# Re-pipelining of the stand-alone feed-forward pass: shorter stage lags, a new issue order on every engine, and SiLU moved from GpSimd to VectorE with its 0.5 folded into the GELU scale

A Trainium2 kernel in raw Bass, reviewed for correctness before it was run.

## The reference

~~~python
import numpy as np
import jax
import jax.numpy as jnp
def _softmax(x, axis=-1):
    return jax.nn.softmax(x, axis=axis)
def _gelu(x):
    return jax.nn.gelu(x, approximate=True)
def _silu(x):
    return jax.nn.silu(x)
def _sigmoid(x):
    return jax.nn.sigmoid(x)
def _layernorm(x, axis=-1, eps=1e-05):
    m = jnp.mean(x, axis=axis, keepdims=True)
    v = jnp.var(x, axis=axis, keepdims=True)
    return (x - m) / jnp.sqrt(v + eps)
def _scatter_add(tgt, idx, src, axis=0):
    return tgt.at[idx].add(src)
def _segment_sum(src, seg, n):
    return jax.ops.segment_sum(src, seg, n)
kernel_name = 'mk_lm_tower_d1_tok_ids2048_r4_dfc9c4'
def setup_inputs(seed: int=0):
    np.random.seed(seed)
    _w = jnp.asarray
    def _rec_inputs():
        import jax
        import jax.numpy as jnp
        _rk = jax.random.key(seed)
        x = jax.random.randint(jax.random.fold_in(_rk, 1), (4, 1024), 0, 127990, jnp.int32)
        return x
    x = _rec_inputs()
    def _L0_tok_setup():
        import jax, jax.numpy as jnp
        import numpy as np
        VOCAB = 32000
        EMBED = 512
        N_TRAIN = 64
        BATCH, SEQ = (4, 1024)
        key = jax.random.key(seed)
        k1, k2, k3, k4 = jax.random.split(key, 4)
        x = jax.random.randint(k1, (BATCH, SEQ), 0, VOCAB, dtype=jnp.int64 if jax.config.jax_enable_x64 else jnp.int32)
        W = jax.random.normal(k2, (VOCAB, EMBED), dtype=jnp.float32)
        delta_values = jax.random.normal(k3, (N_TRAIN * EMBED,), dtype=jnp.float32)
        token_indices = jnp.sort(jax.random.randint(k4, (N_TRAIN,), 0, VOCAB, dtype=jnp.int32))
        return {'x': x, 'W': W, 'delta_values': delta_values, 'token_indices': token_indices}
    _L0_tok_all = _L0_tok_setup()
    _L0_tok_in = {k: v for k, v in _L0_tok_all.items() if k in ('W', 'delta_values', 'token_indices')}
    del _L0_tok_all
    def _L0_attn_setup():
        import jax, jax.numpy as jnp
        import numpy as np
        HIDDEN = 512
        NUM_HEADS = 32
        NUM_KV_HEADS = 8
        HEAD_DIM = HIDDEN // NUM_HEADS
        key = jax.random.key(seed)
        ks = jax.random.split(key, 5)
        s = 0.02
        x = jax.random.normal(ks[0], (2, 512, HIDDEN), dtype=jnp.float32)
        Wq = jax.random.normal(ks[1], (HIDDEN, NUM_HEADS * HEAD_DIM), dtype=jnp.float32) * s
        Wk = jax.random.normal(ks[2], (HIDDEN, NUM_KV_HEADS * HEAD_DIM), dtype=jnp.float32) * s
        Wv = jax.random.normal(ks[3], (HIDDEN, NUM_KV_HEADS * HEAD_DIM), dtype=jnp.float32) * s
        Wo = jax.random.normal(ks[4], (NUM_HEADS * HEAD_DIM, HIDDEN), dtype=jnp.float32) * s
        return {'x': x, 'Wq': Wq, 'Wk': Wk, 'Wv': Wv, 'Wo': Wo}
    _L0_attn_all = _L0_attn_setup()
    _L0_attn_in = {k: v for k, v in _L0_attn_all.items() if k in ('Wq', 'Wk', 'Wv', 'Wo')}
    del _L0_attn_all
    def _L0_ffn_setup():
        import jax, jax.numpy as jnp
        import numpy as np
        EPS = 1e-05
        def rms_norm(x):
            return x * jax.lax.rsqrt(jnp.mean(x * x, axis=-1, keepdims=True) + EPS)
        def act_quant(x):
            scale = 127.0 / jnp.clip(jnp.max(jnp.abs(x), axis=-1, keepdims=True), 1e-05)
            q = jnp.clip(jnp.round(x * scale), -128.0, 127.0) / scale
            return x + jax.lax.stop_gradient(q - x)
        def weight_quant(w):
            scale = 1.0 / jnp.clip(jnp.mean(jnp.abs(w)), 1e-05)
            q = jnp.clip(jnp.round(w * scale), -1.0, 1.0) / scale
            return w + jax.lax.stop_gradient(q - w)
        def bitlinear158(x, w, b):
            xq = act_quant(rms_norm(x))
            wq = weight_quant(w)
            return jnp.einsum('bsd,od->bso', xq, wq) + b
        def layer_norm(x, g, b):
            mu = jnp.mean(x, axis=-1, keepdims=True)
            var = jnp.mean((x - mu) ** 2, axis=-1, keepdims=True)
            return (x - mu) * jax.lax.rsqrt(var + EPS) * g + b
        key = jax.random.key(seed)
        ks = jax.random.split(key, 3)
        d, inner = (512, 2048)
        x = jax.random.normal(ks[0], (4, 512, d), dtype=jnp.float32)
        w1 = jax.random.normal(ks[1], (inner, d), dtype=jnp.float32) * 0.02
        b1 = jnp.zeros((inner,), jnp.float32)
        ln_g = jnp.ones((inner,), jnp.float32)
        ln_b = jnp.zeros((inner,), jnp.float32)
        w2 = jax.random.normal(ks[2], (d, inner), dtype=jnp.float32) * 0.02
        b2 = jnp.zeros((d,), jnp.float32)
        return {'x': x, 'w1': w1, 'b1': b1, 'ln_g': ln_g, 'ln_b': ln_b, 'w2': w2, 'b2': b2}
    _L0_ffn_all = _L0_ffn_setup()
    _L0_ffn_in = {k: v for k, v in _L0_ffn_all.items() if k in ('w1', 'b1', 'ln_g', 'ln_b', 'w2', 'b2')}
    del _L0_ffn_all
    return {'x': x, 'L0_tok_W': _L0_tok_in['W'], 'L0_tok_delta_values': _L0_tok_in['delta_values'], 'L0_tok_token_indices': _L0_tok_in['token_indices'], 'L0_attn_Wq': _L0_attn_in['Wq'], 'L0_attn_Wk': _L0_attn_in['Wk'], 'L0_attn_Wv': _L0_attn_in['Wv'], 'L0_attn_Wo': _L0_attn_in['Wo'], 'L0_ffn_w1': _L0_ffn_in['w1'], 'L0_ffn_b1': _L0_ffn_in['b1'], 'L0_ffn_ln_g': _L0_ffn_in['ln_g'], 'L0_ffn_ln_b': _L0_ffn_in['ln_b'], 'L0_ffn_w2': _L0_ffn_in['w2'], 'L0_ffn_b2': _L0_ffn_in['b2']}
def reference(x, L0_tok_W, L0_tok_delta_values, L0_tok_token_indices, L0_attn_Wq, L0_attn_Wk, L0_attn_Wv, L0_attn_Wo, L0_ffn_w1, L0_ffn_b1, L0_ffn_ln_g, L0_ffn_ln_b, L0_ffn_w2, L0_ffn_b2):
    import jax
    import jax.numpy as jnp
    def _L0_tok_ref(x, W, delta_values, token_indices):
        import jax, jax.numpy as jnp
        import numpy as np
        VOCAB = 32000
        EMBED = 512
        N_TRAIN = 64
        BATCH, SEQ = (4, 1024)
        delta = delta_values.reshape(EMBED, N_TRAIN).T
        W_eff = W.at[token_indices].add(delta)
        return W_eff[x]
    def _L0_attn_ref(x, Wq, Wk, Wv, Wo):
        import jax, jax.numpy as jnp
        import numpy as np
        HIDDEN = 512
        NUM_HEADS = 32
        NUM_KV_HEADS = 8
        HEAD_DIM = HIDDEN // NUM_HEADS
        b, s, _ = x.shape
        q = (x @ Wq).reshape(b, s, NUM_HEADS, HEAD_DIM).transpose(0, 2, 1, 3)
        k = (x @ Wk).reshape(b, s, NUM_KV_HEADS, HEAD_DIM).transpose(0, 2, 1, 3)
        v = (x @ Wv).reshape(b, s, NUM_KV_HEADS, HEAD_DIM).transpose(0, 2, 1, 3)
        rep = NUM_HEADS // NUM_KV_HEADS
        k = jnp.repeat(k, rep, axis=1)
        v = jnp.repeat(v, rep, axis=1)
        scale = HEAD_DIM ** (-0.5)
        attn = jnp.einsum('bhqd,bhkd->bhqk', q, k) * scale
        attn = jax.nn.softmax(attn, axis=-1)
        out = jnp.einsum('bhqk,bhkd->bhqd', attn, v)
        out = out.transpose(0, 2, 1, 3).reshape(b, s, NUM_HEADS * HEAD_DIM)
        return out @ Wo
    def _L0_ffn_ref(x, w1, b1, ln_g, ln_b, w2, b2):
        import jax, jax.numpy as jnp
        import numpy as np
        EPS = 1e-05
        def rms_norm(x):
            return x * jax.lax.rsqrt(jnp.mean(x * x, axis=-1, keepdims=True) + EPS)
        def act_quant(x):
            scale = 127.0 / jnp.clip(jnp.max(jnp.abs(x), axis=-1, keepdims=True), 1e-05)
            q = jnp.clip(jnp.round(x * scale), -128.0, 127.0) / scale
            return x + jax.lax.stop_gradient(q - x)
        def weight_quant(w):
            scale = 1.0 / jnp.clip(jnp.mean(jnp.abs(w)), 1e-05)
            q = jnp.clip(jnp.round(w * scale), -1.0, 1.0) / scale
            return w + jax.lax.stop_gradient(q - w)
        def bitlinear158(x, w, b):
            xq = act_quant(rms_norm(x))
            wq = weight_quant(w)
            return jnp.einsum('bsd,od->bso', xq, wq) + b
        def layer_norm(x, g, b):
            mu = jnp.mean(x, axis=-1, keepdims=True)
            var = jnp.mean((x - mu) ** 2, axis=-1, keepdims=True)
            return (x - mu) * jax.lax.rsqrt(var + EPS) * g + b
        h = jax.nn.silu(bitlinear158(x, w1, b1))
        h = jax.nn.gelu(h, approximate=False)
        h = layer_norm(h, ln_g, ln_b)
        return bitlinear158(h, w2, b2)
    h = _L0_tok_ref(x, L0_tok_W, L0_tok_delta_values, L0_tok_token_indices)
    h = h + _L0_attn_ref(_layernorm(h, axis=-1), L0_attn_Wq, L0_attn_Wk, L0_attn_Wv, L0_attn_Wo)
    h = h + _L0_ffn_ref(_layernorm(h, axis=-1), L0_ffn_w1, L0_ffn_b1, L0_ffn_ln_g, L0_ffn_ln_b, L0_ffn_w2, L0_ffn_b2)
    return h
_drawn_inputs = setup_inputs
def setup_inputs(seed=0):
    import zlib
    import numpy as np
    out = dict(_drawn_inputs(seed))
    spreads = {'L0_ffn_b1': (0.0, 0.1),
     'L0_ffn_ln_g': (1.0, 0.2),
     'L0_ffn_ln_b': (0.0, 0.1),
     'L0_ffn_b2': (0.0, 0.1)}
    factors = {'L0_attn_Wq': 5.52, 'L0_attn_Wk': 4.837}
    for name, (base, spread) in spreads.items():
        noise = np.random.default_rng([zlib.crc32(name.encode()), seed]).standard_normal(out[name].shape)
        drawn = base * np.exp(spread * noise) if base else spread * noise
        out[name] = jnp.asarray(drawn.astype(out[name].dtype))
    for name, factor in factors.items():
        out[name] = (out[name] * factor).astype(out[name].dtype)
    return out
~~~

## The kernel before

This version passed the check below.

Parts that the change does not touch are left out, as marked.

~~~python
from contextlib import ExitStack
import concourse.bass as bass
from concourse import mybir
F32 = mybir.dt.float32
BF16 = mybir.dt.bfloat16
I32 = mybir.dt.int32
U32 = mybir.dt.uint32
ALU = mybir.AluOpType
ACT = mybir.ActivationFunctionType
AX = mybir.AxisListType.X
P = 128
BATCH, SEQ = 4, 1024
TOKENS = BATCH * SEQ
VOCAB, D = 32000, 512
N_TRAIN = 64
HEADS, KV_HEADS, HD = 32, 8, 16
REP = HEADS // KV_HEADS
INNER = 2048
EPS = 1e-5
ROUND = 1.5 * 2.0 ** 23
DC = D // P
TB = SEQ // P
NT = TOKENS // P
IC = INNER // P
HC = HEADS * HD // P
BANK = 512
QH = SEQ // BANK
UC = INNER // BANK
Q_PARTS = (0, 0, 0, 1, 1, 2)
K_PARTS = (0, 1, 2, 0, 1, 0)
PART_ROWS = len(Q_PARTS) * HD
MAX_ROWS = 2
SCORE_ROWS = PART_ROWS + MAX_ROWS
VW = 32
QK_SLOTS = 3
K_RUNS = ((0, 3), (3, 2), (5, 1))
QK_LOADS = (len(Q_PARTS) + len(K_RUNS)) * 16
SEG_ITEMS = TB * REP // 2
GROUP_ITEMS = QH * SEG_ITEMS
ITEMS = KV_HEADS * GROUP_ITEMS
# ... lines 41 to 73 left out
def semaphores(nc, stack):
    def sem(name):
        return stack.enter_context(nc.semaphore(name))
# ... lines 77 to 130 left out
    batch.f_h = [sem(f"h0_loaded{t}") for t in range(TB)]
    batch.wo = sem("wo_in_psum")
    batch.h1 = sem("h1_ready")
    batch.h1_b2 = sem("h1_plus_b2_ready")
# ... lines 135 to 147 left out
    batch.u = sem("u_ready")
    batch.tanh = sem("tanh_ready")
    batch.silu = sem("silu_ready")
    batch.gelu = sem("gelu_ready")
    batch.g_var = sem("g_variance_ready")
    batch.y = sem("y_ready")
# ... lines 154 to 167 left out
def set_up(nc, S, M, A):
    with ExitStack() as ctx:
        def sb(name, shape, dt=F32):
            return ctx.enter_context(nc.sbuf_tensor(name, shape, dt))
# ... lines 172 to 179 left out
        dl_r2 = sb("dl_r2", [P, D])
        stage = sb("stage", [P, DC * INNER])
        abs_part = sb("abs_part", [P, 16])
        abs_sum = sb("abs_sum", [P, 2])
# ... lines 184 to 187 left out
        def _(sp):
            sp.dma_start(rows_of_stage(stage, DC), rows_of(A.w1t)).then_inc(S.ffn_w[0], 16)
            sp.dma_start(xc_i[:], A.x_col).then_inc(S.small, 16)
            for half in range(2):
                rows = slice(half * N_TRAIN, (half + 1) * N_TRAIN)
                sp.dma_start(t_i[rows, :], A.tokens).then_inc(S.small, 16)
                sp.dma_start(dl[rows, :], A.delta_t).then_inc(S.small, 16)
            for dst, src in ((M.wq, A.wq), (M.wk, A.wk), (M.wv, A.wv), (M.wo, A.wo)):
                sp.dma_start(dst[:], rows_of(src)).then_inc(S.proj_w, 16)
            for dst, src in ((M.b1, A.b1), (M.ln_g, A.ln_g), (M.ln_b, A.ln_b), (M.b2, A.b2)):
                sp.dma_start(dst[:], src.partition_broadcast(P)).then_inc(S.proj_w, 16)
            sp.wait_ge(S.w1_read, 1)
            sp.dma_start(rows_of_stage(stage, IC), rows_of(A.w2t)).then_inc(S.ffn_w[1], 16)
            sp.wait_ge(S.proj_w, 8 * 16)
        @block.gpsimd
        def _(pool):
# ... lines 204 to 209 left out
            for w in range(2):
                pool.wait_ge(S.abs_sum, w + 1)
                pool.partition_all_reduce(abs_tot[:, w:w + 1], abs_sum[:, w:w + 1], P,
                                          bass.bass_isa.ReduceOp.add).then_inc(S.abs_tot, 1)
        @block.vector
        def _(dve):
# ... lines 216 to 223 left out
            link(dve.tensor_copy(xc_f[:], xc_i[:]))
            link(dve.tensor_scalar(xc_n[:], xc_f[:], 0.0, float(VOCAB), ALU.is_lt, ALU.mult))
            link(dve.tensor_tensor(xc_f[:], xc_f[:], xc_n[:], ALU.add))
            link(dve.tensor_scalar(xc_f[:], xc_f[:], 0.0, float(VOCAB - 1), ALU.max, ALU.min))
            link(dve.tensor_copy(M.idx_all[:], xc_f[:]))
            link(dve.tensor_copy(M.tok[:], t_i[:]))
            link(dve.tensor_scalar(t_n[:], M.tok[:], 0.0, float(VOCAB), ALU.is_lt, ALU.mult))
            link(dve.tensor_tensor(M.tok[:], M.tok[:], t_n[:], ALU.add))
            lower, upper = slice(0, N_TRAIN), slice(N_TRAIN, P)
            link(dve.tensor_copy(dl_bf[:], dl[:]))
# ... lines 234 to 240 left out
            for w, dst in enumerate((M.w1q, M.w2q)):
                dve.wait_ge(S.ffn_w[w], 16)
                link(dve.tensor_reduce(abs_part[:], stage[:].rearrange("p (c n) -> p c n", c=16), AX,
                                       ALU.add, apply_absolute_value=True))
                dve.tensor_reduce(abs_sum[:, w:w + 1], abs_part[:], AX, ALU.add).then_inc(S.abs_sum, 1)
                dve.wait_ge(S.abs_tot, w + 1)
                link(dve.tensor_scalar(M.w_mean[:, w:w + 1], abs_tot[:, w:w + 1], 1.0 / (D * INNER), 1e-5,
                                       ALU.mult, ALU.max))
                link(dve.reciprocal(w_scale[:, w:w + 1], M.w_mean[:, w:w + 1]))
                link(dve.tensor_scalar(M.w_dq[:, w:w + 1], M.w_mean[:, w:w + 1], 1.0 / 127.0, None, ALU.mult))
                link(dve.tensor_scalar(stage[:], stage[:], w_scale[:, w:w + 1], 1.0, ALU.mult, ALU.min))
                link(dve.tensor_scalar(stage[:], stage[:], -1.0, ROUND, ALU.max, ALU.add))
                last = dve.tensor_scalar(dst[:].rearrange("p c n -> p (c n)"), stage[:], ROUND, None,
                                         ALU.subtract)
                last.then_inc(S.w1_read, 1)
def rows_of_stage(stage, chunks):
    return stage[:].rearrange("p (c n) -> p c n", c=chunks)
def attention_memory(nc, ctx, S1, tag):
    T = Names()
    T.q6 = [ctx.enter_context(nc.sbuf_tensor(f"q6_{i}" + tag, [SCORE_ROWS, REP, SEQ], BF16)) for i in range(QK_SLOTS)]
    T.k6 = [ctx.enter_context(nc.sbuf_tensor(f"k6_{i}" + tag, [SCORE_ROWS, SEQ], BF16)) for i in range(QK_SLOTS)]
    T.half_max = ctx.enter_context(nc.sbuf_tensor("half_max" + tag, [P, 2, S1_BLOCKS], F32))
    T.neg_max = ctx.enter_context(nc.sbuf_tensor("neg_max" + tag, [P, REP * TB], F32))
    T.neg_max_bf = ctx.enter_context(nc.sbuf_tensor("neg_max_bf" + tag, [P, MAX_ROWS * REP * TB], BF16))
    T.max_rows = ctx.enter_context(nc.sbuf_tensor("max_rows" + tag, [MAX_ROWS * REP * TB, P], BF16))
    T.ps_s1 = ctx.enter_context(nc.psum_tensor("ps_s1" + tag, [P, 2, BANK], F32))
# ... lines 267 to 359 left out
def normalise_outputs(pool, S, M, g, n):
    pool.wait_ge(S.rec_ld, 16 * REP * (n + 1))
    if n >= 1:
        pool.wait_ge(S.at, 16 * REP * n)
    pool.tensor_tensor(M.on[:], M.o[:, g % 2, :], M.rec_rows[:], ALU.mult).then_inc(S.on, 1)
def reciprocals(dve, S, M, n):
    dve.wait_ge(S.sum_ld, 16 * (n + 1))
# ... lines 367 to 369 left out
def project(nc, S, M, A, T, b, tag, with_tail):
    with ExitStack() as ctx:
        def sb(name, shape, dt=F32):
            return ctx.enter_context(nc.sbuf_tensor(name + tag, shape, dt))
        def ps(name, shape, dt=F32):
            return ctx.enter_context(nc.psum_tensor(name + tag, shape, dt))
# ... lines 376 to 456 left out
        def _(dve):
# ... lines 458 to 463 left out
            link(dve.tensor_copy(x_f[:], x_i[:]))
            link(dve.tensor_scalar(x_n[:], x_f[:], 0.0, float(VOCAB), ALU.is_lt, ALU.mult))
            link(dve.tensor_tensor(x_f[:], x_f[:], x_n[:], ALU.add))
            link(dve.tensor_scalar(x_f[:], x_f[:], 0.0, float(VOCAB - 1), ALU.max, ALU.min))
            dve.tensor_scalar(hot[:], x_f[:], M.tok[:], None, ALU.is_equal).then_inc(S.hot, 1)
            def embed(t):
                dve.wait_ge(S.gather[t], b * 16 + 16)
                dve.wait_ge(S.delta, t + 1)
                dve.tensor_tensor(h[:, t, :], h[:, t, :], ps_d[:, t % 2, :], ALU.add).then_inc(S.h0, 1)
                dve.wait_ge(S.h0, t + 1)
                link(dve.bn_stats(stats[:, t, :], h[:, t, :]))
                link(dve.bn_aggr(mv[:, t, :], stats[:, t, :]))
                dve.tensor_scalar(veps[:, t:t + 1], mv[:, t, 1:2], EPS, None, ALU.add).then_inc(S.p_var, 1)
            def normalise(t):
                dve.wait_ge(S.p_rstd, t + 1)
                if t >= 2:
                    dve.wait_ge(S.x_tr, t - 1)
                dve.tensor_scalar(xn[:, t % 2, :], h[:, t, :], mv[:, t, 0:1], rstd[:, t:t + 1],
                                  ALU.subtract, ALU.mult).then_inc(S.p_norm, 1)
            def remainder(i):
                scale = HD ** -0.5 if qk_items[i][1] < HC else 1.0
                dve.wait_ge(S.qk_hi, i + 1)
                if i >= 2:
                    dve.wait_ge(S.qk_lo, i - 1)
                dve.scalar_tensor_tensor(out=r1[:, i % 2, :], in0=ps_q[:, i % 2, :], scalar=scale,
                                         in1=parts[:, i % 2, 0, :], op0=ALU.mult,
                                         op1=ALU.subtract).then_inc(S.qk_r1, 1)
            embed(0)
# ... lines 492 to 507 left out
        def _(act):
# ... lines 509 to 519 left out
            def split(i):
                scale = HD ** -0.5 if qk_items[i][1] < HC else 1.0
                act.wait_ge(S.qk_ps, i + 1)
                if i >= 2:
                    act.wait_ge(S.part_st[i % 2], i // 2 * 16)
                act.activation(parts[:, i % 2, 0, :], ps_q[:, i % 2, :], ACT.Copy, scale=scale).then_inc(S.qk_hi, 1)
                act.wait_ge(S.qk_r1, i + 1)
                act.activation(parts[:, i % 2, 1, :], r1[:, i % 2, :], ACT.Copy).then_inc(S.qk_mid, 1)
# ... lines 528 to 586 left out
def attend(nc, S, M, A, T, b, tag, with_ffn):
    with ExitStack() as ctx:
        def sb(name, shape, dt=F32):
            return ctx.enter_context(nc.sbuf_tensor(name + tag, shape, dt))
        def ps(name, shape, dt=F32):
            return ctx.enter_context(nc.psum_tensor(name + tag, shape, dt))
# ... lines 593 to 595 left out
        F = None
        earlier = 1 if with_ffn else 0
        if with_ffn:
            banks = ps("ffn_banks", [P, 1, BANK])
            order = [use[:3] for x in range(ITEMS) for use in ffn_uses_at(x) if use[3] == 0]
            F = ffn_memory(sb, banks, plan_banks(order, {kind: (0,) for kind in ("wo", "xt", "u", "yt", "f2")}),
# ... lines 602 to 606 left out
        def _(sp):
# ... lines 608 to 611 left out
            if with_ffn:
                ffn.load(0)
            for x in range(ITEMS):
                g, y = x // GROUP_ITEMS, x % GROUP_ITEMS
# ... lines 616 to 624 left out
                for t in beside(AT_LOAD, x):
                    ffn.load(t)
                for t in beside(AT_FINISH, x):
                    ffn.store(t)
                for _, kind, group, _ in T.at.get(x, ()):
                    if kind == "max":
# ... lines 631 to 635 left out
        def _(pool):
# ... lines 637 to 640 left out
            for x in range(ITEMS):
# ... lines 642 to 644 left out
                for t in beside(AT_STATS, x):
                    ffn.rstd_h1(t)
                for t in beside(AT_SQUARE_X2, x):
                    ffn.rms_x2(t)
                for t in beside(AT_NORM + 2, x):
                    ffn.add_b2(t)
                for t in beside(AT_SILU, x):
                    ffn.silu(t)
                for t in beside(AT_STATS_G + UC, x):
                    ffn.scale_g(t)
                for t in beside(AT_SQUARE_Y, x):
                    ffn.rms_y(t)
        @block.vector
        def _(dve):
# ... lines 659 to 666 left out
            for x in range(ITEMS):
# ... lines 668 to 671 left out
                for t in beside(AT_RESIDUAL, x):
                    ffn.residual(t)
                for t in beside(AT_STATS, x):
                    ffn.stats_h1(t)
                for t in beside(AT_NORM, x):
                    ffn.norm_x2(t)
                for t in beside(AT_NORM + 1, x):
                    ffn.max_x2(t)
                for t in beside(AT_QUANT_X, x):
                    ffn.scale_x2(t)
                for t in beside(AT_QUANT_X + 1, x):
                    ffn.quantise_x2(t)
                for c in range(UC):
                    for t in beside(AT_U + 2 * c + 1, x):
                        ffn.dequantise_u(t, c)
                    for t in beside(AT_STATS_G + c, x):
                        ffn.stats_g(t, c)
                    for t in beside(AT_MAX_Y + c, x):
                        ffn.max_y(t, c)
                for t in beside(AT_STATS_G + UC, x):
                    ffn.variance_g(t)
                for t in beside(AT_SCALE_Y, x):
                    ffn.scale_y(t)
                for t in beside(AT_QUANT_Y, x):
                    ffn.quantise_y(t)
                for t in beside(AT_FINISH, x):
                    ffn.finish(t)
        @block.scalar
        def _(act):
# ... lines 701 to 715 left out
            for x in range(ITEMS):
                exponentials(x)
                for t in beside(AT_SQUARE_X2, x):
                    ffn.square_x2(t)
                for t in beside(AT_XT + 1, x):
                    ffn.copy_xq_t(t)
                for t in beside(AT_TANH, x):
                    ffn.tanh(t)
                for t in beside(AT_GELU, x):
                    ffn.gelu(t)
                for t in beside(AT_SQUARE_Y, x):
                    ffn.square_y(t)
                for t in beside(AT_ROUND_Y, x):
                    ffn.round_y(t)
                for half in range(2):
                    for t in beside(AT_YT + 2 * half + 1, x):
                        ffn.copy_yq_t(t, half)
                if x >= SEG_ITEMS and x % SEG_ITEMS == 1:
                    outputs(x // SEG_ITEMS - 1)
# ... lines 735 to 775 left out
FFN_PERIOD = 26
AT_LOAD = -18
AT_WO = 0
AT_RESIDUAL = 7
AT_STATS = 8
AT_NORM = 10
AT_SQUARE_X2 = 11
AT_QUANT_X = 13
AT_XT = 16
AT_U = 18
AT_TANH = 26
AT_SILU = 27
AT_GELU = 31
AT_STATS_G = 35
AT_MAX_Y = 47
AT_SQUARE_Y = 47
AT_SCALE_Y = 51
AT_ROUND_Y = 52
AT_QUANT_Y = 54
AT_YT = 60
AT_F2 = 64
AT_FINISH = 67
FFN_SLOTS_BESIDE = dict(h1=4, at=2, x2=1, xq=1, u=2, yq=1)
FFN_SLOTS_ALONE = dict(h1=8, at=3, x2=3, xq=2, u=5, yq=2)
# ... lines 800 to 806 left out
def ffn_uses_at(x):
    pieces = []
    for t in range(TB):
        at = x - FFN_PERIOD * t
        if at - AT_WO in range(0, 2 * HC, 2):
            pieces.append(("wo", t, 0, (at - AT_WO) // 2))
        if at == AT_XT:
            pieces.append(("xt", t, 0, 0))
        if at - AT_U in range(0, 2 * UC, 2):
            pieces.append(("u", t, (at - AT_U) // 2, 0))
        if at - AT_YT in (0, 2):
            pieces.append(("yt", t, (at - AT_YT) // 2, 0))
        if at - AT_F2 in (0, 1):
            pieces.append(("f2", t, 0, at - AT_F2))
    return pieces
def plan_banks(order, rings):
# ... lines 823 to 829 left out
def read_of(S, use):
    kind, t, n = use
    return {"wo": (S.h1, t + 1), "xt": (S.xq_t, t + 1), "u": (S.u, t * UC + n + 1),
            "yt": (S.yq_t, 2 * t + n + 1), "f2": (S.f_o, t + 1)}[kind]
def ffn_memory(sb, banks, plan, slots):
    F = Names()
# ... lines 836 to 842 left out
    F.u = sb("u", [P, slots["u"], INNER])
    F.th = sb("th", [P, INNER])
    F.yq = sb("yq", [P, slots["yq"], INNER], BF16)
    F.yq_t = sb("yq_t", [P, slots["yq"], INNER], BF16)
# ... lines 847 to 861 left out
def ffn_sync(sp, S, A, F, first_token):
    steps = Names()
    def load(t):
        hs, ats = F.slots["h1"], F.slots["at"]
        if t >= hs:
            sp.wait_ge(S.f_o, t - hs + 1)
        sp.dma_start(F.h1[:, t % hs, :], A.h_dram[bass.ds(first_token + t * P, P), :]).then_inc(S.f_h[t], 16)
        if t >= ats:
            sp.wait_ge(S.wo, t - ats + 1)
        sp.dma_start(F.at[:, t % ats], A.attn_dram[:, bass.ds(first_token + t * P, P)].rearrange(
            "(c p) t -> p c t", p=P)).then_inc(S.f_h[t], 16)
    def store(t):
        sp.wait_ge(S.f_o, t + 1)
        sp.dma_start(A.out[bass.ds(first_token + t * P, P), :], F.fo[:, t % 2, :]).then_inc(S.out_st[t % 4], 16)
    def wait_stores():
        for i in range(4):
            sp.wait_ge(S.out_st[i], TB // 4 * 16)
    steps.load, steps.store, steps.wait_stores = load, store, wait_stores
    return steps
def ffn_gpsimd(pool, S, M, F):
    steps = Names()
    n = [0]
    def link(ins):
        n[0] += 1
        ins.then_inc(S.f_pool, 1)
        pool.wait_ge(S.f_pool, n[0])
    def rstd_h1(t):
        pool.wait_ge(S.f_var, t + 1)
        pool.tensor_tensor(col(F.r0, t), col(F.veps, t), M.neg_half[:], ALU.pow).then_inc(S.f_r0, 1)
    def rms_x2(t):
        pool.wait_ge(S.x2_ss, t + 1)
        link(pool.tensor_scalar(col(F.ms, t), col(F.ss, t), 1.0 / D, EPS, ALU.mult, ALU.add))
        pool.tensor_tensor(col(F.r1, t), col(F.ms, t), M.neg_half[:], ALU.pow).then_inc(S.x2_r, 1)
    def add_b2(t):
        h = F.h1[:, t % F.slots["h1"], :]
        pool.wait_ge(S.x2, t + 1)
        pool.tensor_tensor(h, h, M.b2[:], ALU.add).then_inc(S.h1_b2, 1)
    def silu(t):
        u = F.u[:, t % F.slots["u"], :]
        pool.wait_ge(S.tanh, t + 1)
        link(pool.tensor_scalar(F.th[:], F.th[:], 1.0, 0.5, ALU.add, ALU.mult))
        pool.tensor_tensor(u, u, F.th[:], ALU.mult).then_inc(S.silu, 1)
    def scale_g(t):
        u = F.u[:, t % F.slots["u"], :]
        pool.wait_ge(S.g_var, 2 * (t + 1))
        link(pool.tensor_tensor(col(F.gr, t), col(F.gveps, t), M.neg_half[:], ALU.pow))
        link(pool.tensor_scalar(u, u, col(F.gnm, t), col(F.gr, t), ALU.add, ALU.mult))
        link(pool.tensor_tensor(u, u, M.ln_g[:], ALU.mult))
        pool.tensor_tensor(u, u, M.ln_b[:], ALU.add).then_inc(S.y, 1)
    def rms_y(t):
        pool.wait_ge(S.y_ss, t + 1)
        link(pool.tensor_scalar(col(F.yms, t), col(F.yss, t), 1.0 / INNER, EPS, ALU.mult, ALU.add))
        pool.tensor_tensor(col(F.yr, t), col(F.yms, t), M.neg_half[:], ALU.pow).then_inc(S.y_r, 1)
    steps.rstd_h1, steps.rms_x2, steps.add_b2, steps.silu = rstd_h1, rms_x2, add_b2, silu
    steps.scale_g, steps.rms_y = scale_g, rms_y
    return steps
def ffn_vector(dve, S, M, F, link):
    steps = Names()
    hs, xs, qs, us, ys = (F.slots[k] for k in ("h1", "x2", "xq", "u", "yq"))
    def chunk(c):
        return slice(c * BANK, (c + 1) * BANK)
    def residual(t):
        dve.wait_ge(S.wo, t + 1)
        h = F.h1[:, t % hs, :]
        dve.tensor_tensor(h, F.banks[:, F.bank["wo", t, 0], :], h, ALU.add).then_inc(S.h1, 1)
    def stats_h1(t):
        dve.wait_ge(S.h1, t + 1)
        link(dve.bn_stats(F.st[:, t, :], F.h1[:, t % hs, :]))
        link(dve.bn_aggr(F.mv[:, t, :], F.st[:, t, :]))
        dve.tensor_scalar(col(F.veps, t), F.mv[:, t, 1:2], EPS, None, ALU.add).then_inc(S.f_var, 1)
    def norm_x2(t):
        dve.wait_ge(S.f_r0, t + 1)
        if t >= xs:
            dve.wait_ge(S.x2_ss, t - xs + 1)
        dve.tensor_scalar(F.x2[:, t % xs, :], F.h1[:, t % hs, :], F.mv[:, t, 0:1], col(F.r0, t),
                          ALU.subtract, ALU.mult).then_inc(S.x2, 1)
    def max_x2(t):
        dve.wait_ge(S.x2, t + 1)
        link(dve.tensor_reduce(col(F.mx, t), F.x2[:, t % xs, :], AX, ALU.max, apply_absolute_value=True))
    def scales(am, rc, qsc, a, mx, r, w, t):
        link(dve.tensor_scalar(col(am, t), col(mx, t), col(r, t), 1e-5, ALU.mult, ALU.max))
        link(dve.reciprocal(col(rc, t), col(am, t)))
        link(dve.tensor_scalar(col(a, t), col(am, t), M.w_dq[:, w:w + 1], None, ALU.mult))
        return dve.tensor_scalar(col(qsc, t), col(rc, t), 127.0, col(r, t), ALU.mult, ALU.mult)
    def scale_x2(t):
        dve.wait_ge(S.x2_r, t + 1)
        link(scales(F.am, F.rc, F.qs, F.a1, F.mx, F.r1, 0, t))
    def quantise_x2(t):
        x2 = F.x2[:, t % xs, :]
        link(dve.tensor_scalar(x2, x2, col(F.qs, t), ROUND, ALU.mult, ALU.add))
        dve.tensor_scalar(F.xq[:, t % qs, :], x2, ROUND, 127.0, ALU.subtract, ALU.min).then_inc(S.xq, 1)
    def dequantise_u(t, c):
        dve.wait_ge(S.u_ps, t * UC + c + 1)
        if t >= us and c == 0:
            dve.wait_ge(S.yq, t - us + 1)
        dve.scalar_tensor_tensor(out=F.u[:, t % us, chunk(c)], in0=F.banks[:, F.bank["u", t, c], :],
                                 scalar=col(F.a1, t), in1=M.b1[:, chunk(c)], op0=ALU.mult,
                                 op1=ALU.add).then_inc(S.u, 1)
    def stats_g(t, c):
        dve.wait_ge(S.gelu, t + 1)
        dve.bn_stats(F.gst[:, t, 6 * c:6 * c + 6], F.u[:, t % us, chunk(c)]).then_inc(S.g_stats, 1)
    def variance_g(t):
        dve.wait_ge(S.g_stats, UC * (t + 1))
        link(dve.bn_aggr(F.gmv[:, t, :], F.gst[:, t, :]))
        dve.tensor_scalar(col(F.gnm, t), F.gmv[:, t, 0:1], -1.0, None, ALU.mult).then_inc(S.g_var, 1)
        dve.tensor_scalar(col(F.gveps, t), F.gmv[:, t, 1:2], EPS, None, ALU.add).then_inc(S.g_var, 1)
    def max_y(t, c):
        dve.wait_ge(S.y, t + 1)
        dve.tensor_reduce(F.yc[:, t, c:c + 1], F.u[:, t % us, chunk(c)], AX, ALU.max,
                          apply_absolute_value=True).then_inc(S.y_max, 1)
    def scale_y(t):
        dve.wait_ge(S.y_max, UC * (t + 1))
        link(dve.tensor_reduce(col(F.ymx, t), F.yc[:, t, :], AX, ALU.max))
        dve.wait_ge(S.y_r, t + 1)
        scales(F.yam, F.yrc, F.yqs, F.a2, F.ymx, F.yr, 1, t).then_inc(S.y_qs, 1)
    def quantise_y(t):
        dve.wait_ge(S.y_shift, t + 1)
        dve.tensor_scalar(F.yq[:, t % ys, :], F.u[:, t % us, :], ROUND, 127.0, ALU.subtract,
                          ALU.min).then_inc(S.yq, 1)
    def finish(t):
        dve.wait_ge(S.o_ps, t + 1)
        dve.wait_ge(S.h1_b2, t + 1)
        if t >= 2:
            dve.wait_ge(S.out_st[(t - 2) % 4], 16 * ((t - 2) // 4 + 1))
        dve.scalar_tensor_tensor(out=F.fo[:, t % 2, :], in0=F.banks[:, F.bank["f2", t, 0], :],
                                 scalar=col(F.a2, t), in1=F.h1[:, t % hs, :], op0=ALU.mult,
                                 op1=ALU.add).then_inc(S.f_o, 1)
    steps.residual, steps.stats_h1, steps.norm_x2, steps.max_x2 = residual, stats_h1, norm_x2, max_x2
    steps.scale_x2, steps.quantise_x2, steps.dequantise_u = scale_x2, quantise_x2, dequantise_u
    steps.stats_g, steps.variance_g, steps.max_y = stats_g, variance_g, max_y
    steps.scale_y, steps.quantise_y, steps.finish = scale_y, quantise_y, finish
    return steps
def ffn_scalar(act, S, M, F):
    steps = Names()
    xs, qs, us, ys = (F.slots[k] for k in ("x2", "xq", "u", "yq"))
    def square_x2(t):
        act.wait_ge(S.x2, t + 1)
        if t >= qs:
            act.wait_ge(S.xq_tr, t - qs + 1)
        act.activation(F.xq[:, t % qs, :], F.x2[:, t % xs, :], ACT.Square, accum_out=col(F.ss, t)).then_inc(S.x2_ss, 1)
    def copy_xq_t(t):
        act.wait_ge(S.xq_tr, t + 1)
        if t >= qs:
            act.wait_ge(S.u_ps, UC * (t - qs + 1))
        act.activation(F.xq_t[:, t % qs, :], F.banks[:, F.bank["xt", t, 0], :].bitcast(BF16)[:, 0:D],
                       ACT.Copy).then_inc(S.xq_t, 1)
    def tanh(t):
        act.wait_ge(S.u, UC * (t + 1))
        if t >= 1:
            act.wait_ge(S.silu, t)
        act.activation(F.th[:], F.u[:, t % us, :], ACT.Tanh, scale=0.5).then_inc(S.tanh, 1)
    def gelu(t):
        u = F.u[:, t % us, :]
        act.wait_ge(S.silu, t + 1)
        act.activation(u, u, ACT.Gelu).then_inc(S.gelu, 1)
    def square_y(t):
        act.wait_ge(S.y, t + 1)
        if t >= ys:
            act.wait_ge(S.yq_tr, 2 * (t - ys + 1))
        act.activation(F.yq[:, t % ys, :], F.u[:, t % us, :], ACT.Square, accum_out=col(F.yss, t)).then_inc(S.y_ss, 1)
    def round_y(t):
        u = F.u[:, t % us, :]
        act.wait_ge(S.y_qs, t + 1)
        act.activation(u, u, ACT.Identity, bias=M.round_c[:], scale=col(F.yqs, t)).then_inc(S.y_shift, 1)
    def copy_yq_t(t, half):
        act.wait_ge(S.yq_tr, 2 * t + half + 1)
        if t >= ys and half == 0:
            act.wait_ge(S.o_ps, t - ys + 1)
        act.activation(F.yq_t[:, t % ys, half * 2 * BANK:(half + 1) * 2 * BANK],
                       F.banks[:, F.bank["yt", t, half], :].bitcast(BF16), ACT.Copy).then_inc(S.yq_t, 1)
    steps.square_x2, steps.copy_xq_t, steps.tanh, steps.gelu = square_x2, copy_xq_t, tanh, gelu
    steps.square_y, steps.round_y, steps.copy_yq_t = square_y, round_y, copy_yq_t
    return steps
def ffn_tensor(pe, S, M, F):
    steps = Names()
    ats, qs, ys = (F.slots[k] for k in ("at", "xq", "yq"))
    def bank(use):
        if F.before[use] is not None:
            pe.wait_ge(*read_of(S, F.before[use]))
        return F.banks[:, F.bank[use], :]
    def project_out(t, c):
        if c == 0:
            bank(("wo", t, 0))
            pe.wait_ge(S.f_h[t], 32)
        last = pe.matmul(F.banks[:, F.bank["wo", t, 0], :], F.at[:, t % ats, c, :], M.wo[:, c, :],
                         start=(c == 0), stop=(c == HC - 1))
        if c == HC - 1:
            last.then_inc(S.wo, 1)
    def transpose_xq(t):
        out = bank(("xt", t, 0)).bitcast(BF16)
        pe.wait_ge(S.xq, t + 1)
        for c in range(DC):
# ... lines 1054 to 1062 left out
    def transpose_yq(t, half):
        out = bank(("yt", t, half)).bitcast(BF16)
        pe.wait_ge(S.yq, t + 1)
        for c in range(IC // 2):
            ic = half * IC // 2 + c
            last = pe.transpose(out[:, c * P:(c + 1) * P], F.yq[:, t % ys, ic * P:(ic + 1) * P], M.ident_bf[:])
        last.then_inc(S.yq_tr, 1)
    def product_2(t, half):
        if half == 0:
            bank(("f2", t, 0))
        pe.wait_ge(S.yq_t, 2 * t + half + 1)
        for c in range(half * IC // 2, (half + 1) * IC // 2):
            last = pe.matmul(F.banks[:, F.bank["f2", t, 0], :], F.yq_t[:, t % ys, c * P:(c + 1) * P],
                             M.w2q[:, c, :], start=(c == 0), stop=(c == IC - 1), skip_group_check=True)
        if half == 1:
            last.then_inc(S.o_ps, 1)
    def run(kind, t, n, piece):
        if kind == "wo":
            project_out(t, piece)
        elif kind == "xt":
            transpose_xq(t)
        elif kind == "u":
            product_1(t, n)
        elif kind == "yt":
            transpose_yq(t, n)
        else:
            product_2(t, piece)
    steps.run = run
    return steps
def feed_forward(nc, S, M, A, b, tag):
    with ExitStack() as ctx:
        def sb(name, shape, dt=F32):
            return ctx.enter_context(nc.sbuf_tensor(name + tag, shape, dt))
        def steps(*stages):
            return [(stage, s - lag) for s in range(TB + max(lag for _, lag in stages))
                    for stage, lag in stages if 0 <= s - lag < TB]
        banks = ctx.enter_context(nc.psum_tensor("ffn_banks" + tag, [P, 8, BANK], F32))
        kinds = steps(("wo", 0), ("xt", 2), ("u", 2), ("yt", 5), ("f2", 5))
        order = [(kind, t, n) for kind, t in kinds for n in range({"u": UC, "yt": 2}.get(kind, 1))]
        F = ffn_memory(sb, banks, plan_banks(order, {"wo": (0,), "xt": (1,), "u": (2, 3, 4), "yt": (5, 6),
                                                     "f2": (7,)}), slots=FFN_SLOTS_ALONE)
        block = ctx.enter_context(nc.Block())
        @block.sync
        def _(sp):
            tail = output_sync(sp, S, A, M, b * SEQ, 1 - KV_HEADS)
            tail.spread_sums(KV_HEADS - 1)
            tail.place_reciprocals(KV_HEADS - 1)
            tail.place_outputs(KV_HEADS - 1)
            sp.wait_ge(S.at, 16 * REP)
            ffn = ffn_sync(sp, S, A, F, b * SEQ)
            for stage, t in steps((ffn.load, 0), (ffn.store, 7)):
                stage(t)
            ffn.wait_stores()
        @block.gpsimd
        def _(pool):
            normalise_outputs(pool, S, M, KV_HEADS - 1, 0)
            ffn = ffn_gpsimd(pool, S, M, F)
            for stage, t in steps((ffn.rstd_h1, 0), (ffn.rms_x2, 1), (ffn.add_b2, 1), (ffn.silu, 2), (ffn.scale_g, 4),
                                  (ffn.rms_y, 5)):
                stage(t)
        @block.vector
        def _(dve):
            n = [0]
            def link(ins):
                n[0] += 1
                ins.then_inc(S.f_vec, 1)
                dve.wait_ge(S.f_vec, n[0])
            reciprocals(dve, S, M, 0)
            ffn = ffn_vector(dve, S, M, F, link)
            def chunks(*per_chunk):
                def run(t):
                    for stage in per_chunk:
                        for c in range(UC):
                            stage(t, c)
                return run
            for stage, t in steps((ffn.residual, 0), (ffn.stats_h1, 0), (ffn.norm_x2, 1), (ffn.max_x2, 1),
                                  (ffn.scale_x2, 2), (ffn.quantise_x2, 2),
                                  (chunks(ffn.dequantise_u), 2), (chunks(ffn.stats_g), 3), (ffn.variance_g, 3),
                                  (ffn.scale_y, 5), (chunks(ffn.max_y), 4), (ffn.quantise_y, 5),
                                  (ffn.finish, 6)):
                stage(t)
        @block.scalar
        def _(act):
            ffn = ffn_scalar(act, S, M, F)
            def copy_yq_t(t):
                for half in range(2):
                    ffn.copy_yq_t(t, half)
            for stage, t in steps((ffn.square_x2, 1), (ffn.copy_xq_t, 2), (ffn.tanh, 2), (ffn.gelu, 2),
                                  (ffn.square_y, 4), (ffn.round_y, 5), (copy_yq_t, 5)):
                stage(t)
        @block.tensor
        def _(pe):
            ffn = ffn_tensor(pe, S, M, F)
            for kind, t, n in order:
                for piece in range({"wo": HC, "f2": 2}.get(kind, 1)):
                    ffn.run(kind, t, n, piece)
def lm_tower(nc, x_row, x_col, W, delta_t, tokens, wq, wk, wv, wo, w1t, b1, ln_g, ln_b, w2t, b2, out):
    with ExitStack() as ctx:
        setup, batch, batch_range = semaphores(nc, ctx)
        def sb(name, shape, dt=F32):
            return ctx.enter_context(nc.sbuf_tensor(name, shape, dt))
        def dram(name, shape, dt=F32):
            return nc.dram_tensor(name, shape, dt, kind="Internal").ap()
        A = Names()
        A.x_row = x_row
        A.x_col = x_col
        A.W = W
        A.delta_t = delta_t
        A.tokens = tokens
        A.wq = wq
        A.wk = wk
        A.wv = wv
        A.wo = wo
        A.w1t = w1t
        A.b1 = b1
        A.ln_g = ln_g
        A.ln_b = ln_b
        A.w2t = w2t
        A.b2 = b2
        A.out = out
        A.attn_dram = dram("attn_dram", [HEADS * HD, TOKENS])
        A.h_dram = dram("h_dram", [TOKENS, D])
        A.q_dram = dram("q_dram", [3, HC, P, SEQ], BF16)
        A.k_dram = dram("k_dram", [3, P, SEQ], BF16)
        A.max_dram = dram("max_dram", [MAX_ROWS, REP * SEQ], BF16)
        A.sum_dram = dram("sum_dram", [REP * SEQ])
        A.rec_dram = dram("rec_dram", [REP * SEQ])
        M = Names()
# ... lines 1191 to 1201 left out
        M.wv = sb("wv_sb", [P, DC, KV_HEADS * HD])
        M.wo = sb("wo_sb", [P, HC, D])
        M.b1 = sb("b1_sb", [P, INNER])
        M.ln_g = sb("ln_g_sb", [P, INNER])
# ... lines 1206 to 1217 left out
        def attention(b, tag, later):
            stage1 = plan_stage1(ffn_share if later else lambda x: 1)
            with ExitStack() as shared:
                T = attention_memory(nc, shared, stage1, tag)
# ... lines 1222 to 1229 left out
def kernel(**inputs):
# ... lines 1231 to 1237 left out
    laid_out = {
# ... lines 1239 to 1242 left out
        "tokens": a["L0_tok_token_indices"].reshape(n_train, 1),
        "wq": a["L0_attn_Wq"], "wk": a["L0_attn_Wk"], "wv": a["L0_attn_Wv"], "wo": a["L0_attn_Wo"],
        "w1t": a["L0_ffn_w1"].T, "b1": a["L0_ffn_b1"], "ln_g": a["L0_ffn_ln_g"], "ln_b": a["L0_ffn_ln_b"],
        "w2t": a["L0_ffn_w2"].T, "b2": a["L0_ffn_b2"],
# ... lines 1247 to 1249 left out
    for name, v in laid_out.items():
        v = _np.ascontiguousarray(v)
        arrays[f"in_{name}"] = v
        args.append(nc.dram_tensor(f"in_{name}", v.shape, _mybir.dt.from_np(v.dtype), kind="ExternalInput").ap())
    out = nc.dram_tensor("out_0", (x.size, dim), _mybir.dt.from_np(_np.dtype("float32")), kind="ExternalOutput").ap()
# ... lines 1255 to 1258 left out
~~~

## The change

The change shortens the software pipeline of the last batch's feed-forward. Lags drop so that a token block finishes five steps after its load instead of six, and each engine's stages are reordered to issue ready work first. The SiLU product becomes one VectorE `scalar_tensor_tensor`, `(th + 1) * u`, which takes two full-width passes off GpSimd. The missing factor of one half is restored by `scale=0.5` in the `ACT.Gelu` activation, and the GpSimd SiLU used beside attention is changed to the same convention.

~~~diff
--- before.py
+++ after.py
@@ -898,9 +898,9 @@
         pool.tensor_tensor(h, h, M.b2[:], ALU.add).then_inc(S.h1_b2, 1)
     def silu(t):
         u = F.u[:, t % F.slots["u"], :]
         pool.wait_ge(S.tanh, t + 1)
-        link(pool.tensor_scalar(F.th[:], F.th[:], 1.0, 0.5, ALU.add, ALU.mult))
+        link(pool.tensor_scalar(F.th[:], F.th[:], 1.0, 1.0, ALU.add, ALU.mult))
         pool.tensor_tensor(u, u, F.th[:], ALU.mult).then_inc(S.silu, 1)
     def scale_g(t):
         u = F.u[:, t % F.slots["u"], :]
         pool.wait_ge(S.g_var, 2 * (t + 1))
@@ -956,8 +956,13 @@
             dve.wait_ge(S.yq, t - us + 1)
         dve.scalar_tensor_tensor(out=F.u[:, t % us, chunk(c)], in0=F.banks[:, F.bank["u", t, c], :],
                                  scalar=col(F.a1, t), in1=M.b1[:, chunk(c)], op0=ALU.mult,
                                  op1=ALU.add).then_inc(S.u, 1)
+    def silu(t):
+        u = F.u[:, t % us, :]
+        dve.wait_ge(S.tanh, t + 1)
+        dve.scalar_tensor_tensor(out=u, in0=F.th[:], scalar=1.0, in1=u, op0=ALU.add,
+                                 op1=ALU.mult).then_inc(S.silu, 1)
     def stats_g(t, c):
         dve.wait_ge(S.gelu, t + 1)
         dve.bn_stats(F.gst[:, t, 6 * c:6 * c + 6], F.u[:, t % us, chunk(c)]).then_inc(S.g_stats, 1)
     def variance_g(t):
@@ -987,9 +992,9 @@
                                  scalar=col(F.a2, t), in1=F.h1[:, t % hs, :], op0=ALU.mult,
                                  op1=ALU.add).then_inc(S.f_o, 1)
     steps.residual, steps.stats_h1, steps.norm_x2, steps.max_x2 = residual, stats_h1, norm_x2, max_x2
     steps.scale_x2, steps.quantise_x2, steps.dequantise_u = scale_x2, quantise_x2, dequantise_u
-    steps.stats_g, steps.variance_g, steps.max_y = stats_g, variance_g, max_y
+    steps.silu, steps.stats_g, steps.variance_g, steps.max_y = silu, stats_g, variance_g, max_y
     steps.scale_y, steps.quantise_y, steps.finish = scale_y, quantise_y, finish
     return steps
 def ffn_scalar(act, S, M, F):
     steps = Names()
@@ -1012,9 +1017,9 @@
         act.activation(F.th[:], F.u[:, t % us, :], ACT.Tanh, scale=0.5).then_inc(S.tanh, 1)
     def gelu(t):
         u = F.u[:, t % us, :]
         act.wait_ge(S.silu, t + 1)
-        act.activation(u, u, ACT.Gelu).then_inc(S.gelu, 1)
+        act.activation(u, u, ACT.Gelu, scale=0.5).then_inc(S.gelu, 1)
     def square_y(t):
         act.wait_ge(S.y, t + 1)
         if t >= ys:
             act.wait_ge(S.yq_tr, 2 * (t - ys + 1))
@@ -1096,9 +1101,9 @@
         def steps(*stages):
             return [(stage, s - lag) for s in range(TB + max(lag for _, lag in stages))
                     for stage, lag in stages if 0 <= s - lag < TB]
         banks = ctx.enter_context(nc.psum_tensor("ffn_banks" + tag, [P, 8, BANK], F32))
-        kinds = steps(("wo", 0), ("xt", 2), ("u", 2), ("yt", 5), ("f2", 5))
+        kinds = steps(("xt", 1), ("u", 1), ("wo", 0), ("yt", 4), ("f2", 4))
         order = [(kind, t, n) for kind, t in kinds for n in range({"u": UC, "yt": 2}.get(kind, 1))]
         F = ffn_memory(sb, banks, plan_banks(order, {"wo": (0,), "xt": (1,), "u": (2, 3, 4), "yt": (5, 6),
                                                      "f2": (7,)}), slots=FFN_SLOTS_ALONE)
         block = ctx.enter_context(nc.Block())
@@ -1109,17 +1114,17 @@
             tail.place_reciprocals(KV_HEADS - 1)
             tail.place_outputs(KV_HEADS - 1)
             sp.wait_ge(S.at, 16 * REP)
             ffn = ffn_sync(sp, S, A, F, b * SEQ)
-            for stage, t in steps((ffn.load, 0), (ffn.store, 7)):
+            for stage, t in steps((ffn.load, 0), (ffn.store, 5)):
                 stage(t)
             ffn.wait_stores()
         @block.gpsimd
         def _(pool):
             normalise_outputs(pool, S, M, KV_HEADS - 1, 0)
             ffn = ffn_gpsimd(pool, S, M, F)
-            for stage, t in steps((ffn.rstd_h1, 0), (ffn.rms_x2, 1), (ffn.add_b2, 1), (ffn.silu, 2), (ffn.scale_g, 4),
-                                  (ffn.rms_y, 5)):
+            for stage, t in steps((ffn.rms_x2, 1), (ffn.rms_y, 4), (ffn.rstd_h1, 0), (ffn.add_b2, 1),
+                                  (ffn.scale_g, 2)):
                 stage(t)
         @block.vector
         def _(dve):
             n = [0]
@@ -1134,22 +1139,21 @@
                     for stage in per_chunk:
                         for c in range(UC):
                             stage(t, c)
                 return run
-            for stage, t in steps((ffn.residual, 0), (ffn.stats_h1, 0), (ffn.norm_x2, 1), (ffn.max_x2, 1),
-                                  (ffn.scale_x2, 2), (ffn.quantise_x2, 2),
-                                  (chunks(ffn.dequantise_u), 2), (chunks(ffn.stats_g), 3), (ffn.variance_g, 3),
-                                  (ffn.scale_y, 5), (chunks(ffn.max_y), 4), (ffn.quantise_y, 5),
-                                  (ffn.finish, 6)):
+            for stage, t in steps((ffn.scale_x2, 1), (ffn.quantise_x2, 1), (ffn.scale_y, 4), (ffn.residual, 0),
+                                  (ffn.stats_h1, 0), (chunks(ffn.stats_g), 2), (ffn.variance_g, 2),
+                                  (chunks(ffn.dequantise_u), 1), (ffn.norm_x2, 0), (ffn.quantise_y, 4),
+                                  (ffn.max_x2, 0), (chunks(ffn.max_y), 3), (ffn.silu, 1), (ffn.finish, 5)):
                 stage(t)
         @block.scalar
         def _(act):
             ffn = ffn_scalar(act, S, M, F)
             def copy_yq_t(t):
                 for half in range(2):
                     ffn.copy_yq_t(t, half)
-            for stage, t in steps((ffn.square_x2, 1), (ffn.copy_xq_t, 2), (ffn.tanh, 2), (ffn.gelu, 2),
-                                  (ffn.square_y, 4), (ffn.round_y, 5), (copy_yq_t, 5)):
+            for stage, t in steps((ffn.copy_xq_t, 1), (ffn.round_y, 4), (ffn.square_x2, 0), (ffn.tanh, 1),
+                                  (ffn.square_y, 3), (copy_yq_t, 4), (ffn.gelu, 1)):
                 stage(t)
         @block.tensor
         def _(pe):
             ffn = ffn_tensor(pe, S, M, F)
~~~

## The check

The check is the build for the chip, then a run in the instruction-level simulator with its race detector on. The run must end, and the outputs must be finite and agree with the reference within bounds. The ways it can end:

A. it passes
B. a data race: two accesses to the same memory (SBUF, PSUM or DRAM) that nothing orders, a PSUM bank conflict among them
C. a semaphore race: a wait that different increments can meet, or an increment or clear that is not ordered with a wait and can change what the wait sees
D. deadlock or hang: instructions wait on each other for ever, whether the build finds the cycle, the simulator stops, or the run times out
E. NaN or inf turns up in an output or on the way
F. wrong values: finite, but they differ from the reference by more than the check allows
G. a read of memory that was never written or still holds another tile's data, or an access out of bounds
H. the build refuses the kernel: no space, an operand or instruction that the hardware rules do not allow, or a check of the builder such as low-precision accumulation
I. the chip stops the program with an error

## The review, before the run

**Numerics.** `F.th` holds tanh(u/2), so `(th + 1) * u` is 2·silu(u), and `ACT.Gelu, scale=0.5` sees silu(u). The GpSimd version now multiplies by 1.0 and yields the same 2·silu, so both paths agree with the shared `gelu`. Safe.

**New VectorE `silu`.** It waits `S.tanh >= t + 1`. ScalarE's `tanh` itself waited `S.u >= UC * (t + 1)`, so all four `dequantise_u` writes precede it. The next `tanh` waits `S.silu >= t` before it overwrites the single `F.th`. `gelu` waits `S.silu`. Each pass has only one engine incrementing `S.silu`. Both inputs are full 128-partition SBUF tiles. Safe.

**Slots.**
- `u` has five; `dequantise_u(t)` for t >= 5 waits `S.yq >= t - 4`, met one or more steps earlier.
- `x2` has three, guarded by `S.x2_ss`.
- `xq` has two. `quantise_x2` overwrites the junk of `square_x2` after the chain `x2_ss` → `rms_x2` → `x2_r`.
- `yq` has two, guarded by `S.yq_tr`.
- `h1` has eight, so it is never reused. `add_b2` waits `S.x2`, after the last VectorE read that needs h1 without b2.

**Later cross-engine order.** `scale_y(s-4)` needs `max_y` and `square_y` from step s-1 and `rms_y`, which is early on GpSimd in step s. `round_y`, `quantise_y`, `yt`, `f2` and `finish` follow consistently. No cycle was found there.

**Tensor engine against VectorE, early steps.** This is the place that deserves the least trust. The tensor order for step s is now `("xt", 1), ("u", 1), ("wo", 0)`. At s = 1 that is xt(0), u(0,0), u(0,1), u(0,2), u(0,3), wo(1).

The u ring is `(2, 3, 4)`, three banks, while UC = 2048 / 512 = 4. Chunks 0 to 2 take fresh banks. Chunk 3 must reuse one, bank 2 if the ring is walked in order. `bank(use)` then runs `pe.wait_ge(*read_of(S, F.before[use]))`, and for `("u", 0, 0)` that is `(S.u, 1)`. The body of `product_1` is not shown, but it needs this guard for the earlier version to be race-free.

`S.u` is incremented only by `dequantise_u`. VectorE's step 1 runs `scale_x2(0)`, `quantise_x2(0)`, `residual(1)`, `stats_h1(1)`, then `chunks(ffn.dequantise_u)` for t = 0. `residual(1)` begins with `dve.wait_ge(S.wo, t + 1)`, that is `S.wo >= 2`. The second increment of `S.wo` comes from the last matmul of wo(1), which stands behind u(0,3) in the tensor queue.

The state at that point is:
- Tensor engine: at u(0,3), waits `S.u >= 1`; `S.u` is 0.
- VectorE: at `residual(1)`, waits `S.wo >= 2`; `S.wo` is 1.
- GpSimd: at `rstd_h1(1)`, waits `S.f_var >= 2`, behind VectorE.
- ScalarE: at `square_x2(1)`, waits `S.x2 >= 2`, behind VectorE.

No other engine increments `S.u` or `S.wo`, so nothing breaks the cycle. Stale counts from the pass beside attention cannot help: the earlier version relied on zero-based counts in this block.

The old order was immune. Tensor ran wo(s) before u(s-2), and `residual(s)` came first on VectorE, so wo never queued behind a u bank wait. A fourth u bank would remove this wait for t = 0 only; issuing `wo` before `u`, or `dequantise_u` before `residual`, cuts the cycle.

**Before the stall.** Steps 0 and 1 up to that point show no unordered access. The attention passes changed only in two immediates and one scale.

Chances: A 4%, B 2%, C 1%, D 90%, E 0.5%, F 1%, G 0.5%, H 1%, I 0%.

Forecast: D

## The result

The version deadlocked.

~~~text
DeadlockException: Deadlock detected!
simulate(): machine quiescent with 33 timeline(s) still parked — deadlock:
  core 0 I-12259: parked on SemWait { wait: SyncWait { sync_type: semaphore, id: 170, ant_name: Some("wo_in_psum"), wait_mode: sem_ge_imm, wait_value: Some(2), wait_reg: None }, receive_overhead_ns: 0 }
  core 0 I-12300: parked on SemWait { wait: SyncWait { sync_type: semaphore, id: 177, ant_name: Some("h1_variance_ready"), wait_mode: sem_ge_imm, wait_value: Some(2), wait_reg: None }, receive_overhead_ns: 35 }
  core 0 I-12302: parked on DeviceAcquire { device: Engine { engine: Pool, component: WAIT_STAGE }, role: OTHER, parts: DeviceParts { mask: 65535, mode: 0 } }
  core 0 I-12304: parked on DeviceAcquire { device: Engine { engine: Pool, component: WAIT_STAGE }, role: OTHER, parts: DeviceParts { mask: 65535, mode: 0 } }
  core 0 I-12306: parked on DeviceAcquire { device: Engine { engine: Pool, component: WAIT_STAGE }, role: OTHER, parts: DeviceParts { mask: 65535, mode: 0 } }
  core 0 I-12308: parked on DeviceAcquire { device: Engine { engine: Pool, component: WAIT_STAGE }, role: OTHER, parts: DeviceParts { mask: 65535, mode: 0 } }
  core 0 I-12310: parked on DeviceAcquire { device: Engine { engine: Pool, component: WAIT_STAGE }, role: OTHER, parts: DeviceParts { mask: 65535, mode: 0 } }
  core 0 I-12312: parked on DeviceAcquire { device: Engine { engine: Pool, component: WAIT_STAGE }, role: OTHER, parts: DeviceParts { mask: 65535, mode: 0 } }
  core 0 I-12314: parked on DeviceAcquire { device: Engine { engine: Pool, component: WAIT_STAGE }, role: OTHER, parts: DeviceParts { mask: 65535, mode: 0 } }
  core 0 I-12316: parked on DeviceAcquire { device: Engine { engine: Pool, component: WAIT_STAGE }, role: OTHER, parts: DeviceParts { mask: 65535, mode: 0 } }
  core 0 I-12324: parked on DeviceAcquire { device: Engine { engine: Pool, component: ISSUE_QUEUE }, role: OTHER, parts: DeviceParts { mask: 65535, mode: 0 } }
  core 0 I-12483: parked on SemWait { wait: SyncWait { sync_type: semaphore, id: 170, ant_name: Some("wo_in_psum"), wait_mode: sem_ge_imm, wait_value: Some(2), wait_reg: None }, receive_overhead_ns: 7 }
  core 0 I-12485: parked on DeviceAcquire { device: Engine { engine: DVE, component: WAIT_STAGE }, role: OTHER, parts: DeviceParts { mask: 65535, mode: 0 } }
  core 0 I-12487: parked on DeviceAcquire { device: Engine { engine: DVE, component: WAIT_STAGE }, role: OTHER, parts: DeviceParts { mask: 65535, mode: 0 } }
  core 0 I-12489: parked on DeviceAcquire { d
~~~

## The repair

A later version passed the same check. Against the failing version:

~~~diff
--- before.py
+++ after.py
@@ -1096,19 +1096,19 @@
     return steps
 def feed_forward(nc, S, M, A, b, tag):
     with ExitStack() as ctx:
         def sb(name, shape, dt=F32):
             return ctx.enter_context(nc.sbuf_tensor(name + tag, shape, dt))
         def steps(*stages):
             return [(stage, s - lag) for s in range(TB + max(lag for _, lag in stages))
                     for stage, lag in stages if 0 <= s - lag < TB]
         banks = ctx.enter_context(nc.psum_tensor("ffn_banks" + tag, [P, 8, BANK], F32))
-        kinds = steps(("xt", 1), ("u", 1), ("wo", 0), ("yt", 4), ("f2", 4))
+        kinds = steps(("wo", 0), ("xt", 1), ("u", 1), ("yt", 4), ("f2", 4))
         order = [(kind, t, n) for kind, t in kinds for n in range({"u": UC, "yt": 2}.get(kind, 1))]
         F = ffn_memory(sb, banks, plan_banks(order, {"wo": (0,), "xt": (1,), "u": (2, 3, 4), "yt": (5, 6),
                                                      "f2": (7,)}), slots=FFN_SLOTS_ALONE)
         block = ctx.enter_context(nc.Block())
         @block.sync
         def _(sp):
             tail = output_sync(sp, S, A, M, b * SEQ, 1 - KV_HEADS)
             tail.spread_sums(KV_HEADS - 1)
             tail.place_reciprocals(KV_HEADS - 1)
~~~

## Why

The fault is the issue order of the stand-alone feed-forward's tensor stages, set against the VectorE order of the same change:

`kinds = steps(("xt", 1), ("u", 1), ("wo", 0), ("yt", 4), ("f2", 4))`

On VectorE, `(ffn.residual, 0)` stands before `(chunks(ffn.dequantise_u), 1)`.

At step 1 the two queues read as follows, in code order.

- **Tensor engine:** xt(0), u(0,0), u(0,1), u(0,2), u(0,3), then wo(1).
- **VectorE:** `scale_x2(0)`, `quantise_x2(0)`, `residual(1)`, `stats_h1(1)`, then `dequantise_u(0, 0..3)`.

Block 0 has four u chunks (`UC = INNER // BANK` = 4), and the ring `"u": (2, 3, 4)` has three banks. Whatever the left-out body of `plan_banks` does, at least one of the four must reuse a bank that an earlier chunk of the same block filled. Before it does, `pe.wait_ge(*read_of(S, F.before[use]))` asks for `S.u`, which only `dequantise_u` increments.

So the tensor engine stops inside u(0,·), with wo(1) queued behind. VectorE stops at `dve.wait_ge(S.wo, t + 1)` in `residual(1)`, which needs `S.wo >= 2`, with `dequantise_u(0, ·)` queued behind. The tensor engine waits for VectorE's later work, and VectorE waits for the tensor engine's later work.

The message agrees with this. I-12483, followed by DVE entries, is parked on `wo_in_psum` with `wait_value: Some(2)`. I-12300, followed by Pool entries, is parked on `h1_variance_ready` at 2. That fits `rstd_h1(1)`, which needs `stats_h1(1)` behind the blocked residual.

I-12259 also waits for `wo_in_psum` at 2. That fits the sync engine in `load(4)`: with `at=3`, `sp.wait_ge(S.wo, t - ats + 1)` asks for 2. The GpSimd and sync entries are victims outside the cycle.

**Repair.** The only changed line puts `("wo", 0)` first:

`kinds = steps(("wo", 0), ("xt", 1), ("u", 1), ("yt", 4), ("f2", 4))`

Now wo(1) needs only its bank, freed by `residual(0)` in step 0, and its loads. `residual(1)` then passes, VectorE reaches `dequantise_u(0, 0)`, and the u bank wait is met. This removes the circular wait and does not merely quiet a check. No wait was dropped, and the ring sizes stay the same.

**What has nothing to do with it.** The repaired version keeps and passes with the VectorE `silu`, the factors 1.0 and 0.5, `ACT.Gelu, scale=0.5`, the shorter lags, and the GpSimd, ScalarE and store schedules. The VectorE order is one side of the cycle, but it is harmless once wo comes first.

**Not settled.** The printed message breaks off before any tensor-engine entry, so its wait on `S.u` is derived from the code. The bodies of `product_1` and `plan_banks` are left out. The counts alone do not tell the stand-alone pass from the pass beside attention, where `residual(1)` asks for the same value. The repair, which touches only `feed_forward`, points to the stand-alone pass.

## On a chip

It would hang a chip too: both sides are semaphore waits written in the kernel, and no engine's remaining work can meet them. The Trainium skill, page "Debugging Trainium Hangs", lists an unsatisfiable set of semaphore waits as a cause of kernel hangs; no chip run is shown.

## The review in hindsight

The forecast and the cause were right. The deciding step was laying step 1 out queue by queue and setting four u chunks against three banks, which put wo(1) behind a wait on `S.u` and `dequantise_u(0)` behind a wait on `S.wo`. The values it predicted for VectorE (`S.wo >= 2`) and GpSimd (`S.f_var >= 2`) are the ones in the message. One of the remedies it named, issuing `wo` before `u`, is the one the repair used.

Some flaws remain. The state list leaves out the sync engine, which would stand at `load(4)` with the same `S.wo >= 2`. The attention passes changed in one immediate (0.5 to 1.0) and one scale, not in two immediates. The words "wo never queued behind a u bank wait" are too broad: in the old order wo(s + 1) stood behind the u waits of step s, but their release, `dequantise_u(s - 2, ·)`, preceded `residual(s + 1)` on VectorE.

The sentence "A fourth u bank would remove this wait for t = 0 only" also misleads. With four banks walked in order, chunk c of block t would reuse the bank of chunk c of block t-1. `dequantise_u(t-1, c)` is issued one step earlier and does not depend on the wo now queued. The later waits would remain but be met, so the cycle would be gone for every block (not run). All eight banks are already assigned, so a fourth u bank would have to come from another ring.

## What to carry to other kernels

When a pipeline's issue order changes on several engines, write out the first steps of each queue side by side, and check that no producer stands behind a wait whose release stands behind that producer's own consumer. Compare the uses per step of each PSUM ring with its bank count: four chunks in three banks means the tensor engine needs the reader to run within the same step. A wait that was harmless at one place in a queue can close a cycle once other work is moved behind it.
